# Nine-phase transformer with relative attention, attention blocks, feed-forward and expert layers

A Trainium2 kernel in raw Bass, and a series of changes to it. Each change is traced through the code, then its result is given.

The kernel runs nine phases over token tiles held in `X`, and `meet` joins the five engines after each phase. Within a phase, `walk` drives each engine's `step` with up to three parts: `head` prepares tile n + 2, `front` works on tile n + 1 and `back` finishes tile n, with double buffers chosen by `u` and `v`. In the first phase the tensor engine projects into PSUM banks 0 and 1, turns probabilities into context in banks 2 and 3, and forms scores in banks 4 to 7. The vector engine adds biases, takes row maxima and normalises, the scalar engine computes exponentials and drains the context banks, and the sync queue shifts the relative scores through DRAM. Counting semaphores, attached to the producing instructions, order all of this.

## The inputs

The reference program's inputs, by name, type and shape:

~~~text
x: float32 [64, 64, 128]
ctx_1024: float32 [64, 64, 128]
mask_BxSx1_ff1: float32 [64, 64, 1]
mask_BxSx1024_bf0: bool [64, 64, 128]
mask_Bx1xSxS2_if1: int32 [64, 1, 64, 64]
mask_Bx1xSxS2_ik0: int32 [64, 1, 64, 64]
L0_xattn_content_bias: float32 [16, 64]
L0_xattn_position_bias: float32 [16, 64]
L0_xattn_Wq: float32 [128, 1024]
L0_xattn_Wk: float32 [128, 1024]
L0_xattn_Wv: float32 [128, 1024]
L0_xattn_Wr: float32 [128, 1024]
L0_xattn_Wo: float32 [1024, 128]
L0_xattn_ln1_g: float32 [128]
L0_xattn_ln1_b: float32 [128]
L0_xattn_W1: float32 [128, 512]
L0_xattn_b1: float32 [512]
L0_xattn_W2: float32 [512, 128]
L0_xattn_b2: float32 [128]
L0_xattn_ln2_g: float32 [128]
L0_xattn_ln2_b: float32 [128]
L1_xattn_msa_Wv: float32 [8, 8]
L1_xattn_msa_Wk: float32 [8, 8]
L1_xattn_msa_Wq: float32 [8, 8]
L1_xattn_msa_Wo: float32 [128, 128]
L1_xattn_msa_bo: float32 [128]
L1_xattn_ca_Wv: float32 [8, 8]
L1_xattn_ca_Wk: float32 [8, 8]
L1_xattn_ca_Wq: float32 [8, 8]
L1_xattn_ca_Wo: float32 [128, 128]
L1_xattn_ca_bo: float32 [128]
L1_xattn_ff_W1: float32 [512, 128]
L1_xattn_ff_b1: float32 [512]
L1_xattn_ff_W2: float32 [128, 512]
L1_xattn_ff_b2: float32 [128]
L1_xattn_ln1_g: float32 [128]
L1_xattn_ln1_b: float32 [128]
L1_xattn_ln2_g: float32 [128]
L1_xattn_ln2_b: float32 [128]
L1_xattn_ln3_g: float32 [128]
L1_xattn_ln3_b: float32 [128]
L2_xattn_Wt: float32 [128, 128]
L2_xattn_bt: float32 [128]
L2_xattn_Wv: float32 [128, 128]
L2_xattn_bv: float32 [128]
L2_xattn_Wg: float32 [128, 256]
L2_xattn_bg: float32 [128]
L2_xattn_gamma: float32 [128]
L2_xattn_beta: float32 [128]
L3_xattn_sa_ln_g: float32 [128]
L3_xattn_sa_ln_b: float32 [128]
L3_xattn_sa_in_w: float32 [384, 128]
L3_xattn_sa_in_b: float32 [384]
L3_xattn_sa_out_w: float32 [128, 128]
L3_xattn_sa_out_b: float32 [128]
L3_xattn_ca_q_ln_g: float32 [128]
L3_xattn_ca_q_ln_b: float32 [128]
L3_xattn_ca_kv_ln_g: float32 [128]
L3_xattn_ca_kv_ln_b: float32 [128]
L3_xattn_ca_in_w: float32 [384, 128]
L3_xattn_ca_in_b: float32 [384]
L3_xattn_ca_out_w: float32 [128, 128]
L3_xattn_ca_out_b: float32 [128]
L3_xattn_moe_ln_g: float32 [128]
L3_xattn_moe_ln_b: float32 [128]
L3_xattn_router_w: float32 [8, 128]
L3_xattn_router_b: float32 [8]
L3_xattn_e_fc1_w: float32 [8, 512, 128]
L3_xattn_e_fc1_b: float32 [8, 512]
L3_xattn_e_fc2_w: float32 [8, 128, 512]
L3_xattn_e_fc2_b: float32 [8, 128]
~~~

## The kernel

This version passes the check below. Parts that the changes do not touch are left out, as marked.

~~~python
from contextlib import ExitStack
import numpy as np
import concourse.bass as bass
from concourse import mybir
F32 = mybir.dt.float32
BF16 = mybir.dt.bfloat16
U8 = mybir.dt.uint8
I32 = mybir.dt.int32
U32 = mybir.dt.uint32
ALU = mybir.AluOpType
ACT = mybir.ActivationFunctionType
AX = mybir.AxisListType
P = 128
S = 64
D = 128
H = 16
KL = 128
DK = 64
HD = D // H
FF = 512
FC = FF // P
NE = 8
QT = 4
EPS = 1e-5
MASKED = -1e20
LOWEST = -3e38
COLS = {}
# ... lines 28 to 32 left out
NCOLS = sum(n for _, n in COLS.values())
ROWS = ("ln01_g", "ln01_b", "l0_b2", "ln02_g", "ln02_b", "msa_bo", "ln11_g", "ln11_b", "ca1_bo", "ln12_g",
        "ln12_b", "l1_b2", "ln13_g", "ln13_b", "l2_g", "l2_b", "sa_bv", "sa_bo", "ca_bv", "ca_bo", "misc")
def wait(e, sem, value):
    if not (isinstance(value, int) and value <= 0):
        e.wait_ge(sem, value)
def wait_alone(e, sem, value):
    wait(e, sem, value)
    e.nop(nofuse=True)
def opening(k):
    return isinstance(k, int) and k == -1
def walk(e, units, step):
    step(-1, 0, True, False, False)
    step(-1, 1, True, True, False)
    with e.Fori(0, units // 2 - 1) as k:
        step(k, 0, True, True, True)
        step(k, 1, True, True, True)
    step(units // 2 - 1, 0, False, True, True)
    step(units // 2 - 1, 1, False, False, True)
def build(nc, a, out, phases=None):
    NB = a["x"].shape[0]
    NT = NB * S // P
    NQ = NT // QT
    ctx = ExitStack()
    with ctx:
        def sb(name, shape, dt=F32):
            return ctx.enter_context(nc.sbuf_tensor("sb_" + name, shape, dt))
        sems = {}
        def sem(name):
            if name not in sems:
                sems[name] = ctx.enter_context(nc.semaphore("is_" + name))
            return sems[name]
        PS = ctx.enter_context(nc.psum_tensor("PS", [P, 8, 512], F32))
        X = sb("X", [P, NT, D])
# ... lines 67 to 86 left out
        def col(name):
            at, n = COLS[name]
            return cols[:, at:at + n]
        def row(name):
            return rows[:, ROWS.index(name), :]
        taken = [0]
        def carve(shape, start=None):
            if start is not None:
                taken[0] = start
            n = int(np.prod(shape))
# ... lines 97 to 99 left out
            if len(shape) == 2:
                v = v.rearrange("p (a b) -> p a b", a=shape[0])
            elif len(shape) == 3:
                v = v.rearrange("p (a b c) -> p a b c", a=shape[0], b=shape[1])
            elif len(shape) == 4:
                v = v.rearrange("p (a b c d) -> p a b c d", a=shape[0], b=shape[1], c=shape[2])
            return v
        loads = [(cols[:, :], a["cols"]), (rows[:, :, :], a["rows"].partition_broadcast(P)),
                 (ident[:, :], a["ident"]), (token_mask[:, :], a["token_mask"]),
                 (w_l0ff1[:, :], a["l0_W1"]), (w_l0ff2[:, :, :], a["l0_W2"]),
                 (w_l1ff1[:, :], a["l1_W1"]), (w_l1ff2[:, :, :], a["l1_W2"]),
# ... lines 111 to 114 left out
        def meet(e, phase):
            e.drain().then_inc(sem("phase_done"), 1)
            e.wait_ge(sem("phase_done"), 5 * (phase + 1))
        QK, QR, VO = (tables[:, i] for i in range(3))
# ... lines 119 to 122 left out
        wr = carve((H, DK))
        peT = carve((KL,))
        rT = carve((H, KL))[0:DK]
        cbT = carve((H,))[0:DK]
        pbT = carve((H,))[0:DK]
        pb_wide = carve((H, P))[0:DK]
        key_bias = sb("key_bias", [P, H])
        rel_bias = sb("rel_bias", [P, H, KL])
        l0_loads = [(wqT, a["l0_WqT"]), (wkT, a["l0_WkT"]), (wvT, a["l0_WvT"]), (wo0, a["l0_Wo"]),
                    (wr, a["l0_Wr"]), (peT, a["peT"]), (cbT, a["l0_cb"]), (pbT, a["l0_pb"])]
        kv_tok = carve((2, 2, D), 0)
        kvT = carve((2, 2, 2, S))
        qkT = carve((2, H, S))
        rel_sb = carve((H, KL + 1))
        rel_shifted = carve((2, 8, KL))
        probs = carve((2, 2, 8, KL))
        probsT = carve((2, 8 * P))
        pkvT = carve((H, P))
        row_max = carve((2, 2, 8))
        neg_max = carve((2, 2, 8))
        row_sum = carve((2, 2, 8))
        row_inv = carve((2, 2, 8))
        mask8 = ctx.enter_context(nc.sbuf_tensor("mask8", [S, 2, 2, KL], U8))
        mask_bias = ctx.enter_context(nc.sbuf_tensor("mask_bias", [S, 2, 2, KL], BF16))
        scratch = nc.dram_tensor("rel_scratch", [2, H, S * (KL + 1)], F32, kind="Internal").ap()
        SCALE0 = float(DK) ** -0.5
        ctx_in, x_in = a["ctx"], a["x"]
        def use_head(m):
            return m if isinstance(m, int) and m < 2 else 9 * m
        def use_rel(m, g):
            return 2 + g if isinstance(m, int) and m == 0 else 9 * m + 1 + g
        def use_qk(m, g):
            return use_rel(m, g) + 4
        def l0_sync(e, c):
            for i, (dst, src) in enumerate(l0_loads):
# ... lines 158 to 164 left out
            def load_tokens(k, u, m):
                wait_alone(e, sem("l0_context_done"), 8 * (m - 1))
                wait_alone(e, sem("l0_mask_ready"), m - 1)
                e.dma_start(kv_tok[0:S, u], ctx_in[bass.ds(2 * m, 2)].rearrange("b s d -> s b d"))\
                    .then_inc(sem(f"l0_kv_loaded{u}"), 16)
                e.dma_start(kv_tok[S:P, u], x_in[bass.ds(2 * m, 2)].rearrange("b s d -> s b d"))\
                    .then_inc(sem(f"l0_kv_loaded{u}"), 16)
                e.dma_start(mask8[:, u], a["mask0"][bass.ds(2 * m, 2)].rearrange("b s k -> s b k"))\
                    .then_inc(sem(f"l0_mask_loaded{u}"), 16)
            def shift_relative(m):
                wait_alone(e, sem("l0_projections_drained"), use_rel(m, 3) + 1)
                wait_alone(e, sem("l0_rel_read"), 32 * m)
                for b in range(2):
                    e.dma_start(scratch[b].rearrange("h (q c) -> q h c", q=S), rel_sb[S * b:S * b + S])\
                        .then_inc(sem("l0_rel_written"), 16)
                wait_alone(e, sem("l0_rel_written"), 32 * m + 32)
                wait_alone(e, sem("l0_rows_done"), 4 * m)
                for hh in range(2):
                    src = scratch[:, :, S:S + S * KL].rearrange("b (n two) (q k) -> two q (b n) k", two=2, q=S)
                    e.dma_start(rel_shifted[S * hh:S * hh + S].rearrange("p b n k -> p (b n) k"), src[hh])\
                        .then_inc(sem("l0_rel_read"), 16)
            def step(k, u, head, front, back):
                n = 2 * k + u
                if head and opening(k):
                    load_tokens(k, u, n + 2)
                if front:
                    shift_relative(n + 1)
                if head and not opening(k):
                    load_tokens(k, u, n + 2)
            walk(e, NT, step)
        def l0_pool(e, c):
            e.memset(half_power[:, :], -0.5)
            e.wait_ge(sem("params_loaded"), 16 * len(loads))
            for i in range(2):
                e.tensor_copy(twice[:, S * i:S * i + S], ident[0:S, 0:S])
            meet(e, 0)
            e.memset(rel_sb[:, :, 0:1], 0.0).then_inc(sem("l0_rel_pad"), 1)
            def step(k, u, head, front, back):
                if head:
                    m = 2 * k + u + 2
                    e.wait_ge(sem(f"l0_mask_loaded{u}"), 16 * (k + 2))
                    wait_alone(e, sem("l0_rows_done"), 4 * (m - 1))
                    e.tensor_scalar(mask_bias[:, u], mask8[:, u], MASKED, None, ALU.mult)\
                        .then_inc(sem("l0_mask_ready"), 1)
            walk(e, NT, step)
        def l0_tensor(e, c):
            e.wait_ge(sem("l0_weights_loaded"), 16 * len(l0_loads))
            used = [0]
            def bank():
                n = used[0]
                used[0] += 1
                wait(e, sem("l0_table_drained"), n - 1)
                return PS[:, n % 2]
            e.wait_ge(sem("l0_pb_wide"), 1)
            for q in range(4):
                o = bank()
                for i in range(4):
                    h = 4 * q + i
                    ins = e.matmul(o[0:DK, i * KL:(i + 1) * KL], wr[:, h], peT, start=True, stop=True)
                ins.then_inc(sem("l0_table_done"), 1)
            o = bank()
            for h in range(H):
                ins = e.matmul(o[:, h:h + 1], wkT[:, h], cbT[:, h:h + 1], start=True, stop=True)
            ins.then_inc(sem("l0_table_done"), 1)
            e.wait_ge(sem("l0_table_drained"), 4)
            for left, right in ((wqT, wkT), (wvT, wo0), (wqT, rT), (pb_wide, rT)):
                for q in range(4):
                    o = bank()
                    for i in range(4):
                        h = 4 * q + i
                        ins = e.matmul(o[:, i * P:(i + 1) * P], left[:, h], right[:, h], start=True, stop=True)
                    ins.then_inc(sem("l0_table_done"), 1)
            meet(e, 0)
            def step(k, u, head, front, back):
                n = 2 * k + u
                m, v = n + 1, 1 - u
                if opening(k):
                    transpose_kv(k, u, n + 2)
                if front:
                    shift = 0 if opening(k) else u
                    e.wait_ge(sem("l0_projections_drained"), use_head(m) + 1)
                    for g in range(4):
                        wait(e, sem("l0_projections_drained"), use_rel(m, g) - 1)
                        e.matmul(PS[:, (shift + g) % 2], kvT[:, v, 1], QR[:, 4 * g:4 * g + 4],
                                 start=True, stop=True).then_inc(sem("l0_projected"), 1)
                    for g in range(4):
                        wait(e, sem("l0_projections_drained"), use_qk(m, g) - 1)
                        for i in range(4):
                            ins = e.matmul(PS[:, (shift + g) % 2, i * P:i * P + P], QK[:, 4 * g + i],
                                           kvT[:, v, 1], start=True, stop=True)
                        ins.then_inc(sem("l0_projected"), 1)
                if back:
                    def drained(j):
                        if j == 0:
                            wait(e, sem("l0_context_drained"), 8 * n)
                        elif j == 1:
                            wait(e, sem("l0_out_added"), n)
                        else:
                            wait(e, sem("l0_context_drained"), 8 * n + j - 1)
                        return PS[:, 2 + (u + j) % 2]
                    for b in range(2):
                        e.wait_ge(sem("l0_probs_ready"), 2 * n + b + 1)
                        for g in range(2):
                            o = drained(2 * b + g)
                            for i in range(4):
                                ins = e.transpose(o[:, i * P:i * P + P], probs[:, u, b, 4 * g + i], ident[:, :])
                            ins.then_inc(sem("l0_context_done"), 1)
                    for b in range(2):
                        for g in range(2):
                            o = drained(4 + 2 * b + g)
                            e.wait_ge(sem("l0_context_drained"), 8 * n + 2 * b + g + 1)
                            e.matmul(o, kv_tok[:, u, b], probsT[:, b, 512 * g:512 * g + 512], start=True, stop=True)\
                                .then_inc(sem("l0_context_done"), 1)
                    o = drained(8)
                    e.wait_ge(sem("l0_context_drained"), 8 * n + 8)
                    for h in range(H):
                        ins = e.matmul(o[:, 0:D], pkvT[:, h], VO[:, h], start=(h == 0), stop=(h == H - 1))
                    ins.then_inc(sem("l0_out_done"), 1)
                if front:
                    e.wait_ge(sem("l0_projections_drained"), use_qk(m, 3) + 1)
                    e.wait_ge(sem("l0_mask_ready"), m + 1)
                    for g in range(4):
                        b = g // 2
                        if g == 2 and head and not opening(k):
                            transpose_kv(k, u, n + 2)
                        o = PS[:, 4 + g]
                        wait(e, sem("l0_rows_done"), 4 * (m - 1) + g + 1)
                        e.matmul(o.rearrange("p (i k) -> p i k", i=4), twice[:, :],
                                 mask_bias[:, v, b].unsqueeze(1).to_broadcast([S, 4, KL]),
                                 start=True, stop=False, skip_group_check=True)
                        for i in range(4):
                            h = 8 * (g % 2) + 2 * i
                            ins = e.matmul(o[:, i * KL:i * KL + KL], qkT[:, b, h:h + 2],
                                           kvT[:, v, :, b], start=False, stop=(i == 3), skip_group_check=True)
                        ins.then_inc(sem("l0_scores_done"), 1)
            def transpose_kv(k, u, m):
                e.wait_ge(sem(f"l0_kv_loaded{u}"), 32 * (k + 2))
                wait(e, sem("l0_projections_drained"), use_head(m) - 1)
                for b in range(2):
                    ins = e.transpose(PS[:, u, b * P:b * P + P], kv_tok[:, u, b], ident[:, :])
                ins.then_inc(sem("l0_projected"), 1)
            walk(e, NT, step)
        def l0_vector(e, c):
            e.wait_ge(sem("l0_weights_loaded"), 16 * len(l0_loads))
            e.tensor_copy(pb_wide, pbT.unsqueeze(2).to_broadcast([DK, H, P])).then_inc(sem("l0_pb_wide"), 1)
            n = 0
            for q in range(4):
                e.wait_ge(sem("l0_table_done"), n + 1)
                e.tensor_copy(rT[:, 4 * q:4 * q + 4], PS[0:DK, n % 2].rearrange("p (i k) -> p i k", i=4))\
                    .then_inc(sem("l0_table_drained"), 1)
                n += 1
            e.wait_ge(sem("l0_table_done"), n + 1)
            e.tensor_copy(key_bias[:, :], PS[:, n % 2, 0:H]).then_inc(sem("l0_table_drained"), 1)
            n += 1
            for table in (QK, VO, QR, rel_bias):
                for q in range(4):
                    e.wait_ge(sem("l0_table_done"), n + 1)
                    e.tensor_copy(table[:, 4 * q:4 * q + 4], PS[:, n % 2].rearrange("p (i k) -> p i k", i=4))\
                        .then_inc(sem("l0_table_drained"), 1)
                    n += 1
            meet(e, 0)
            e.wait_ge(sem("l0_rel_pad"), 1)
            def keep_kvT(m, u):
                e.wait_ge(sem("l0_projected"), use_head(m) + 1)
                wait(e, sem("l0_scores_done"), 4 * (m - 1))
                e.tensor_copy(kvT[:, u], PS[:, u, 0:2 * KL].rearrange("p (b a k) -> p a b k", b=2, a=2))\
                    .then_inc(sem("l0_projections_drained"), 1)
            def step(k, u, head, front, back):
                n = 2 * k + u
                m, v = n + 1, 1 - u
                shift = 0 if opening(k) else u
                if opening(k):
                    keep_kvT(n + 2, u)
                if front:
                    wait(e, sem("l0_rel_written"), 32 * m)
                    for g in range(4):
                        e.wait_ge(sem("l0_projected"), use_rel(m, g) + 1)
                        e.tensor_tensor(rel_sb[:, 4 * g:4 * g + 4, 1:KL + 1],
                                        PS[:, (shift + g) % 2].rearrange("p (i k) -> p i k", i=4),
                                        rel_bias[:, 4 * g:4 * g + 4], ALU.add)\
                            .then_inc(sem("l0_projections_drained"), 1)
                if back:
                    for b in range(2):
                        e.wait_ge(sem("l0_exp_done"), 2 * n + b + 1)
                        e.reciprocal(row_inv[:, u, b], row_sum[:, u, b]).then_inc(sem("l0_inv_ready"), 1)
                    for b in range(2):
                        e.wait_ge(sem("l0_inv_ready"), 2 * n + b + 1)
                        e.tensor_tensor(probs[:, u, b], probs[:, u, b],
                                        row_inv[:, u, b].unsqueeze(2).to_broadcast([P, 8, KL]), ALU.mult)\
                            .then_inc(sem("l0_probs_ready"), 1)
                if front:
                    wait(e, sem("l0_scores_done"), 4 * m)
                    for g in range(4):
                        e.wait_ge(sem("l0_projected"), use_qk(m, g) + 1)
                        e.tensor_tensor(qkT[:, :, 4 * g:4 * g + 4].rearrange("p b i q -> p i b q"),
                                        PS[:, (shift + g) % 2].rearrange("p (i b q) -> p i b q", i=4, b=2),
                                        key_bias[:, 4 * g:4 * g + 4].unsqueeze(2).unsqueeze(3)
                                        .to_broadcast([P, 4, 2, S]), ALU.add)\
                            .then_inc(sem("l0_projections_drained"), 1)
                if back:
                    e.wait_ge(sem("l0_out_done"), n + 1)
                    xn = X[:, bass.ds(n, 1)].rearrange("p a d -> p (a d)")
                    e.tensor_tensor(xn, xn, PS[:, 2 + u, 0:D], ALU.add).then_inc(sem("l0_out_added"), 1)
                if front:
                    e.wait_ge(sem("l0_rel_read"), 32 * m + 32)
                    for g in range(4):
                        b = g // 2
                        wait_alone(e, sem("l0_scores_done"), 4 * m + g + 1)
                        for i in range(4):
                            hp = 4 * (g % 2) + i
                            ins = e.tensor_tensor_reduce(probs[:, v, b, hp], PS[:, 4 + g, i * KL:i * KL + KL],
                                                         rel_shifted[:, b, hp], 1.0, LOWEST, ALU.add, ALU.max,
                                                         row_max[:, v, b, hp:hp + 1])
                        ins.then_inc(sem("l0_rows_done"), 1)
                        if g % 2:
                            e.wait_ge(sem("l0_rows_done"), 4 * m + g + 1)
                            e.tensor_scalar(neg_max[:, v, b], row_max[:, v, b], -SCALE0, None, ALU.mult)\
                                .then_inc(sem("l0_max_ready"), 1)
                        if g == 1 and head and not opening(k):
                            keep_kvT(n + 2, u)
            walk(e, NT, step)
        def l0_scalar(e, c):
            meet(e, 0)
            def step(k, u, head, front, back):
                n = 2 * k + u
                if back:
                    for b in range(2):
                        for g in range(2):
                            j = 2 * b + g
                            e.wait_ge(sem("l0_context_done"), 8 * n + j + 1)
                            if j == 0:
                                wait(e, sem("l0_context_done"), 8 * n)
                            e.activation(probsT[:, b, 512 * g:512 * g + 512], PS[:, 2 + (u + j) % 2], ACT.Copy)\
                                .then_inc(sem("l0_context_drained"), 1)
                    wait(e, sem("l0_out_done"), n)
                    for b in range(2):
                        for g in range(2):
                            j = 4 + 2 * b + g
                            e.wait_ge(sem("l0_context_done"), 8 * n + j + 1)
                            e.activation(pkvT[:, 8 * g:8 * g + 8, S * b:S * b + S],
                                         PS[:, 2 + (u + j) % 2].rearrange("p (h q) -> p h q", h=8), ACT.Copy)\
                                .then_inc(sem("l0_context_drained"), 1)
                if front:
                    m, v = n + 1, 1 - u
                    for b in range(2):
                        e.wait_ge(sem("l0_max_ready"), 2 * m + b + 1)
                        for hp in range(8):
                            ins = e.activation(probs[:, v, b, hp], probs[:, v, b, hp], ACT.Exp,
                                               bias=neg_max[:, v, b, hp:hp + 1], scale=SCALE0,
                                               accum_out=row_sum[:, v, b, hp:hp + 1])
                        ins.then_inc(sem("l0_exp_done"), 1)
            walk(e, NT, step)
        y_tok = carve((2, D), 0)
        c_tok = carve((2, D))
        c_norm = carve((2, D))
        norm_a = carve((D,))
        norm_b = carve((D,))
        y_stats = carve((2, 6))
        c_stats = carve((2, 6))
        moments = carve((2, 2, 2))
        var_eps = carve((2, 2))
        inv_std = carve((2, 2))
        yT = carve((2, P))
        cT = carve((2, P))
        q_sb = carve((2, P))
        k_sb = carve((2, P))
        q_masked = carve((2, 2, 4, S))
        k_masked = carve((2, 2, 4, S))
# ... lines 433 to 439 left out
        mask_int = ctx.enter_context(nc.sbuf_tensor("mask_int", [S, 2, 2, S], I32))
        att_mask = ctx.enter_context(nc.sbuf_tensor("att_mask", [S, 2, 2, S], BF16))
        SCALE1, SCALE3 = float(D) ** -0.5, float(HD) ** -0.5
        ATT = [
# ... lines 444 to 452 left out
        def tile(t):
            return X[:, bass.ds(t, 1)].rearrange("p a d -> p (a d)")
        def att_sync(e, c):
            cross, masked = c["cross"], c["mask"]
            def step(k, u, head, front, back):
                m = 2 * k + u + 2
                if head and cross is not None:
                    if "cnorm" in c:
                        wait_alone(e, sem("att_c_normed"), m - 1)
                    else:
                        wait_alone(e, sem("att_transposed"), c["i"] * NT + m - 1)
                    e.dma_start(c_tok[:, u], ctx_in[bass.ds(2 * m, 2)].rearrange("b s d -> (b s) d"))\
                        .then_inc(sem(f"att_c_loaded{u}"), 16)
                if head and masked:
                    wait_alone(e, sem("att_mask_ready"), c["mi"] * NT + m - 1)
                    e.dma_start(mask_int[:, u], a[masked][bass.ds(2 * m, 2)].rearrange("b s k -> s b k"))\
                        .then_inc(sem(f"att_mask_loaded{u}"), 16)
            walk(e, NT, step)
        def att_pool(e, c):
            base = c["i"] * NT
            norm_cross = "cnorm" in c
            def step(k, u, head, front, back):
                n = 2 * k + u
                if front:
                    m, v = base + n + 1, 1 - u
                    e.wait_ge(sem("att_qk_kept"), m + 1)
                    wait(e, sem("att_scores_done"), 2 * (m - 1))
                    e.tensor_tensor(k_masked[:, v], k_sb[:, v].rearrange("p (b k) -> p b k", b=2).unsqueeze(2)
                                    .to_broadcast([P, 2, 4, S]),
                                    col("place").unsqueeze(1).unsqueeze(3).to_broadcast([P, 2, 4, S]), ALU.mult)\
                        .then_inc(sem("att_k_masked"), 1)
                if head:
                    m = base + n + 2
                    parts = 2 if norm_cross else 1
                    wait_alone(e, sem("att_moments"), m + 1)
                    e.tensor_scalar(var_eps[:, u, 0:parts], moments[:, u, 0:parts, 1], EPS, None, ALU.add)\
# ... lines 489 to 492 left out
                    if c["mask"]:
# ... lines 494 to 496 left out
                        wait_alone(e, sem("att_scores_done"), 2 * (m - 1))
                        e.tensor_scalar(att_mask[:, u], mask_int[:, u], 0.0, MASKED, ALU.is_equal, ALU.mult)\
                            .then_inc(sem("att_mask_ready"), 1)
                    e.wait_ge(sem("att_normed"), m + 1)
                    xn = tile(n + 2)
                    e.tensor_tensor(xn, xn if "pre" in c else y_tok[:, u], row(c["bias"]), ALU.add)\
                        .then_inc(sem("att_base_ready"), 1)
            walk(e, NT, step)
        def att_tensor(e, c):
# ... lines 506 to 509 left out
            def step(k, u, head, front, back):
                n = base + 2 * k + u
                if front:
# ... lines 513 to 515 left out
                    wait(e, sem("att_v_ready"), m)
                    src = yT if cross is None else cT
                    e.matmul(PS[:, 1, 0:P], wq, yT[:, v], start=True, stop=True)
                    e.matmul(PS[:, 1, P:2 * P], wk, src[:, v], start=True, stop=True)
# ... lines 520 to 524 left out
                if back:
                    for b in range(2):
                        e.wait_ge(sem("att_exp_done"), 2 * n + b + 1)
                        for i in range(4):
                            ins = e.transpose(PS[:, 4 + b, i * P:i * P + P], att_probs[:, u, b, 2 * i:2 * i + 2],
                                              ident[:, :])
                        ins.then_inc(sem("att_probsT_done"), 1)
                if front:
# ... lines 533 to 536 left out
                    for b in range(2):
                        wait(e, sem("att_shifted"), 2 * m + b - 1)
                        o = PS[:, 2 + b]
                        if c["mask"]:
                            e.matmul(o.rearrange("p (i k) -> p i k", i=8), twice[:, :],
                                     att_mask[:, v, b].unsqueeze(1).to_broadcast([S, 8, S]),
                                     start=True, stop=False, skip_group_check=True)
                        for g in range(2):
                            ins = e.matmul(o[:, 256 * g:256 * g + 256], q_masked[:, v, b, 2 * g:2 * g + 2],
                                           k_masked[:, v, b], start=not c["mask"], stop=True,
                                           skip_group_check=True)
                        ins.then_inc(sem("att_scores_done"), 1)
# ... lines 549 to 559 left out
                if back:
                    e.wait_ge(sem("att_ctx_ready"), n + 1)
                    wait_alone(e, sem("att_added"), n)
                    for b in range(2):
                        ins = e.transpose(PS[0:S, 7, P * b:P * b + P], att_ctx[:, b], ident[:, :])
                    ins.then_inc(sem("att_ctxT_done"), 1)
                if head:
                    e.wait_ge(sem("att_normed"), n + 3)
                    wait(e, sem("att_T_kept"), n + 2)
                    ins = e.transpose(PS[:, 0, 0:P], y_tok[:, u], ident[:, :])
                    if cross is not None:
                        if norm_cross:
                            e.wait_ge(sem("att_c_normed"), n - base + 3)
# ... lines 573 to 584 left out
        def att_vector(e, c):
# ... lines 586 to 595 left out
            def step(k, u, head, front, back):
# ... lines 597 to 632 left out
                if front:
                    for b in range(2):
# ... lines 635 to 638 left out
                        e.tensor_tensor(att_probs[:, v, b], s3, att_max[:, v, b].unsqueeze(2)
                                        .to_broadcast([P, 8, S]), ALU.subtract).then_inc(sem("att_shifted"), 1)
                if back:
                    e.wait_ge(sem("att_pv_done"), n + 1)
                    pv = PS[:, 6, 0:16 * (HD + 1)].rearrange("p (b i w) -> p b i w", b=2, w=HD + 1)
                    e.reciprocal(den_inv, pv[:, :, :, HD]).then_inc(sem("att_den_ready"), 1)
                    e.wait_ge(sem("att_den_ready"), n + 1)
                    wait(e, sem("att_ctxT_done"), n)
                    e.tensor_tensor(att_ctx, pv[:, :, :, 0:HD], den_inv.unsqueeze(3).to_broadcast([P, 2, 8, HD]),
                                    ALU.mult).then_inc(sem("att_ctx_ready"), 1)
                if head:
                    m = n + 2
# ... lines 651 to 654 left out
                    if "pre" in c:
                        if norm_cross:
                            e.tensor_scalar(c_norm[:, u], c_tok[:, u], moments[:, u, 1, 0:1], inv_std[:, u, 1:2],
                                            ALU.subtract, ALU.mult).then_inc(sem("att_c_normed"), 1)
                        e.tensor_scalar(y_tok[:, u], tile(m - base), mean, inv_std[:, u, 0:1],
                                        ALU.subtract, ALU.mult).then_inc(sem("att_normed"), 1)
                    else:
                        e.scalar_tensor_tensor(norm_a, tile(m - base), mean, row(c["g"]), ALU.subtract, ALU.mult)\
# ... lines 663 to 732 left out
        def tiles(m):
            return X[:, bass.ds(QT * m, QT)]
        def quad_norm_pool(e, base, k, u):
            m = base + 2 * k + u + 2
            wait_alone(e, sem("quad_moments"), m + 1)
            e.tensor_scalar(q_var_eps[:, u], q_moments[:, u, :, 1], EPS, None, ALU.add).then_inc(sem("quad_var_eps"), 1)
            wait_alone(e, sem("quad_var_eps"), m + 1)
            e.tensor_tensor(q_inv_std[:, u], q_var_eps[:, u], half_power[:, :], ALU.pow)\
                .then_inc(sem("quad_inv_std"), 1)
        def quad_moments_vector(e, base, k, u):
            m = base + 2 * k + u + 2
            for t in range(QT):
                ins = e.bn_stats(q_stats[:, u, t], X[:, bass.ds(QT * (m - base) + t, 1)].rearrange("p a d -> p (a d)"))
            ins.then_inc(sem("quad_stats"), 1)
            wait_alone(e, sem("quad_stats"), m + 1)
            for t in range(QT):
                ins = e.bn_aggr(q_moments[:, u, t], q_stats[:, u, t])
            ins.then_inc(sem("quad_moments"), 1)
# ... lines 751 to 777 left out
        def quad_transpose_tensor(e, base, k, u):
            m = base + 2 * k + u + 2
            e.wait_ge(sem("quad_normed"), m + 1)
            wait(e, sem("quad_T_kept"), m)
            for t in range(QT):
                ins = e.transpose(PS[:, 0, P * t:P * t + P], q_tok[:, u, t], ident[:, :])
            ins.then_inc(sem("quad_transposed"), 1)
        def quad_keep_scalar(e, base, k, u, gb=None):
            m = base + 2 * k + u + 2
            e.wait_ge(sem("quad_transposed"), m + 1)
            if gb:
                ins = e.activation(qT[:, u], PS[:, 0], ACT.Identity, bias=col(gb[1]), scale=col(gb[0]))
            else:
                ins = e.activation(qT[:, u], PS[:, 0], ACT.Copy)
            ins.then_inc(sem("quad_T_kept"), 1)
        ff_h = carve((2, FC, QT * P), quad_end)
        FFN = [dict(i=0, q=0, w1=w_l0ff1, w2=w_l0ff2, b1="l0_b1", b2="l0_b2", norm=("ln01_g", "ln01_b"), masked=True),
               dict(i=1, q=1, w1=w_l1ff1, w2=w_l1ff2, b1="l1_b1", b2="l1_b2", norm=("ln12_g", "ln12_b"), masked=False)]
        def ff_pool(e, c):
            def step(k, u, head, front, back):
                if head:
                    m = 2 * k + u + 2
                    quad_norm_pool(e, c["q"] * NQ, k, u)
                    e.wait_ge(sem("quad_normed"), c["q"] * NQ + m + 1)
                    e.tensor_tensor(tiles(m), q_tok[:, u], row(c["b2"]).unsqueeze(1).to_broadcast([P, QT, D]), ALU.add)\
                        .then_inc(sem("ff_base_ready"), 1)
            walk(e, NQ, step)
# ... lines 805 to 827 left out
            def step(k, u, head, front, back):
                n = c["i"] * NQ + 2 * k + u
                if head:
                    quad_moments_vector(e, base, k, u)
                    quad_norm_vector(e, base, k, u, c["norm"], c["masked"], sem("ff_base_ready"))
                if back:
                    e.wait_ge(sem("ff_out_done"), n + 1)
                    e.wait_ge(sem("ff_base_ready"), n + 1)
                    xs = tiles(n - c["i"] * NQ)
                    e.tensor_tensor(xs, xs, PS[:, 5 + u].rearrange("p (t d) -> p t d", t=QT), ALU.add)\
                        .then_inc(sem("ff_added"), 1)
            walk(e, NQ, step)
        def ff_scalar(e, c):
            def step(k, u, head, front, back):
                n = c["i"] * NQ + 2 * k + u
                if front:
                    m, v = n + 1, 1 - u
                    wait(e, sem("ff_out_done"), m - 1)
                    for f in range(FC):
                        e.wait_ge(sem("ff_h_done"), FC * m + f + 1)
                        e.activation(ff_h[:, v, f], PS[:, 1 + f], ACT.Relu, bias=col(c["b1"])[:, f:f + 1])\
                            .then_inc(sem("ff_h_ready"), 1)
                if head:
                    wait(e, sem("ff_h_done"), FC * (n + 1))
                    quad_keep_scalar(e, c["q"] * NQ, k, u)
            walk(e, NQ, step)
        NBU = QT * P // S
# ... lines 855 to 872 left out
        LQ = 2
        def l2_pool(e, c):
            def step(k, u, head, front, back):
                n = 2 * k + u
                if head:
                    quad_norm_pool(e, LQ * NQ, k, u)
                if back:
                    wait_alone(e, sem("l2_f_moments"), n + 1)
                    e.tensor_scalar(f_var_eps, f_moments[:, :, 1], EPS, None, ALU.add).then_inc(sem("l2_f_var_eps"), 1)
                    wait_alone(e, sem("l2_f_var_eps"), n + 1)
                    e.tensor_tensor(f_inv_std, f_var_eps, half_power[:, :], ALU.pow).then_inc(sem("l2_f_inv_std"), 1)
            walk(e, NQ, step)
# ... lines 885 to 912 left out
        def l2_vector(e, c):
            e.memset(ones, 1.0).then_inc(sem("l2_ones"), 1)
            e.tensor_scalar(neg_bg, col("bg"), -1.0, None, ALU.mult).then_inc(sem("l2_neg_bg"), 1)
            e.wait_ge(sem("l2_vis_kept"), 2)
            chain = [0]
            def step(k, u, head, front, back):
# ... lines 919 to 921 left out
                if front:
# ... lines 923 to 936 left out
                    e.wait_ge(sem("l2_sum_ready"), m + 1)
                    e.reciprocal(l2_inv, l2_sum).then_inc(sem("l2_inv_ready"), 1)
                    e.wait_ge(sem("l2_inv_ready"), m + 1)
                    e.tensor_tensor(weight, weight, wide(l2_inv), ALU.mult).then_inc(sem("l2_weight_ready"), 1)
                    e.wait_ge(sem("l2_weight_ready"), m + 1)
                    e.tensor_tensor(part, weight, of_unit(vis_gate), ALU.mult).then_inc(sem("l2_part_ready"), 1)
                    e.tensor_tensor(wv, weight, of_unit(vis), ALU.mult).then_inc(sem("l2_wv_ready"), 1)
                    e.wait_ge(sem("l2_part_ready"), m + 1)
                    e.wait_ge(sem("l2_gate_done"), m + 1)
# ... lines 946 to 949 left out
                    e.wait_ge(sem("l2_gate_den"), m + 1)
                    e.reciprocal(tv, part).then_inc(sem("l2_gate_ready"), 1)
                    e.wait_ge(sem("l2_gate_ready"), m + 1)
                    e.wait_ge(sem("l2_wv_ready"), m + 1)
                    e.tensor_tensor(part, tv, wv, ALU.mult).then_inc(sem("l2_gated"), 1)
                    e.wait_ge(sem("l2_gated"), m + 1)
                    wait(e, sem("l2_f_transposed"), m - 1)
# ... lines 957 to 1017 left out
        MQ = 3
        def moe_pool(e, c):
            def step(k, u, head, front, back):
                if head:
                    quad_norm_pool(e, MQ * NQ, k, u)
            walk(e, NQ, step)
# ... lines 1024 to 1035 left out
                def up(x):
                    for f in range(FC):
                        if x:
                            e.wait_ge(sem("moe_h_ready"), (n * NE + x - 1) * FC + f + 1)
                        e.matmul(PS[:, 2 + f], w_e1[:, x, P * f:P * f + P], qT[:, u], start=True, stop=True)\
                            .then_inc(sem("moe_h_done"), 1)
                def down(x):
                    e.wait_ge(sem("moe_h_ready"), (n * NE + x + 1) * FC)
                    wait(e, sem("moe_added"), n * NE + max(x - 1, 0))
                    for t in range(QT):
                        for f in range(FC):
                            ins = e.matmul(PS[:, 6 + x % 2, D * t:D * t + D], e_h[:, x % 2, f, P * t:P * t + P],
                                           w_e2[:, x, f], start=(f == 0), stop=(f == FC - 1))
                    ins.then_inc(sem("moe_down_done"), 1)
# ... lines 1050 to 1067 left out
        def moe_vector(e, c):
            def step(k, u, head, front, back):
# ... lines 1070 to 1073 left out
                if front:
# ... lines 1075 to 1098 left out
                    e.wait_ge(sem("moe_den_ready"), m + 1)
                    e.reciprocal(gates[:, 0], gap_den).then_inc(sem("moe_gate0_ready"), 1)
                    e.wait_ge(sem("moe_gate0_ready"), m + 1)
                    e.tensor_tensor(gates[:, 1], gap_exp, gates[:, 0], ALU.mult).then_inc(sem("moe_gate1_ready"), 1)
                    e.wait_ge(sem("moe_hits_ready"), m + 1)
                    e.wait_ge(sem("moe_gate1_ready"), m + 1)
# ... lines 1105 to 1153 left out
        def moe_sync(e, c):
            def step(k, u, head, front, back):
                n = 2 * k + u
                if back:
                    wait_alone(e, sem("moe_added"), (n + 1) * NE)
                    e.dma_start(out[bass.ds(NBU * n, NBU)].rearrange("(t b) s d -> (b s) t d", b=2), tiles(n))\
                        .then_inc(sem(f"out_written{u}"), 16)
            walk(e, NQ, step)
        L0 = dict(sync=l0_sync, gpsimd=l0_pool, tensor=l0_tensor, vector=l0_vector, scalar=l0_scalar)
        AT = dict(sync=att_sync, gpsimd=att_pool, tensor=att_tensor, vector=att_vector, scalar=att_scalar)
        FN = dict(gpsimd=ff_pool, tensor=ff_tensor, vector=ff_vector, scalar=ff_scalar)
        L2 = dict(gpsimd=l2_pool, tensor=l2_tensor, vector=l2_vector, scalar=l2_scalar)
        MOE = dict(sync=moe_sync, gpsimd=moe_pool, tensor=moe_tensor, vector=moe_vector, scalar=moe_scalar)
        PHASES = [(L0, None), (FN, FFN[0]), (AT, ATT[0]), (AT, ATT[1]), (FN, FFN[1]), (L2, None), (AT, ATT[2]),
                  (AT, ATT[3]), (MOE, None)]
        if phases is not None:
            PHASES = [PHASES[i] for i in phases]
        block = ctx.enter_context(nc.Block())
        @block.sync
        def _(e):
            for n, (kind, c) in enumerate(PHASES):
                if "sync" in kind:
                    kind["sync"](e, c)
                meet(e, n + 1)
            if "out_written0" in sems:
                for u in range(2):
                    e.wait_ge(sem(f"out_written{u}"), 16 * NQ // 2)
            else:
                e.dma_start(out.rearrange("(t b) s d -> (b s) t d", b=2), X[:, :, :]).then_inc(sem("out_written"), 16)
                e.wait_ge(sem("out_written"), 16)
        @block.gpsimd
        def _(e):
            for n, (kind, c) in enumerate(PHASES):
                if "gpsimd" in kind:
                    kind["gpsimd"](e, c)
                meet(e, n + 1)
        @block.tensor
        def _(e):
            for n, (kind, c) in enumerate(PHASES):
                kind["tensor"](e, c)
                meet(e, n + 1)
        @block.vector
        def _(e):
            for n, (kind, c) in enumerate(PHASES):
                kind["vector"](e, c)
                meet(e, n + 1)
        @block.scalar
        def _(e):
            for n, (kind, c) in enumerate(PHASES):
                kind["scalar"](e, c)
                meet(e, n + 1)
def lay_out(i):
    c = np.ascontiguousarray
    f = {k: np.asarray(v) for k, v in i.items()}
    T = {}
    NB = f["x"].shape[0]
# ... lines 1210 to 1227 left out
    def blocks(w):
        o = np.zeros((D, D), np.float32)
        for h in range(H):
            o[HD * h:HD * h + HD, HD * h:HD * h + HD] = w.T
        return o
    def out_rows(w):
        return c(w.T.reshape(2, 2, 4, HD, D).transpose(0, 2, 3, 1, 4).reshape(S, 2, D))
# ... lines 1235 to 1274 left out
def kernel(**inputs):
    import concourse.bacc as _bacc
    from concourse.bass_utils import run_bass_kernel_spmd as _run
    T = lay_out(inputs)
    nc = _bacc.Bacc("TRN2", target_bir_lowering=False, num_devices=1)
    a = {n: nc.dram_tensor(n, v.shape, mybir.dt.from_np(v.dtype), kind="ExternalInput").ap() for n, v in T.items()}
    out = nc.dram_tensor("out_0_dram", T["x"].shape, F32, kind="ExternalOutput").ap()
    build(nc, a, out)
    r = _run(nc, [T], core_ids=[0])
    return r.results[0]["out_0_dram"]
~~~

## The check

Each version is built for the chip and then run in the instruction-level simulator with its race detector on. The run must end, and the outputs must be finite and agree with the reference within bounds. A version can fail by a data race (a PSUM bank conflict among them), a semaphore race, a deadlock, NaN or inf, wrong values, a read of memory that it has not written, or a refusal by the build. The simulator fills memory that was never written with NaN and refuses most reads of bytes that still belong to an earlier tile.

## Change 1, to the kernel above

~~~diff
--- before.py
+++ after.py
@@ -335,23 +335,27 @@
                 shift = 0 if opening(k) else u
                 if opening(k):
                     keep_kvT(n + 2, u)
+                def normalise(b):
+                    e.wait_ge(sem("l0_exp_done"), 2 * n + b + 1)
+                    e.reciprocal(row_inv[:, u, b], row_sum[:, u, b]).then_inc(sem("l0_inv_ready"), 1)
+                    e.wait_ge(sem("l0_inv_ready"), 2 * n + b + 1)
+                    e.tensor_tensor(probs[:, u, b], probs[:, u, b],
+                                    row_inv[:, u, b].unsqueeze(2).to_broadcast([P, 8, KL]), ALU.mult)\
+                        .then_inc(sem("l0_probs_ready"), 1)
                 if front:
                     wait(e, sem("l0_rel_written"), 32 * m)
                     for g in range(4):
+                        if g == 2 and back:
+                            normalise(0)
                         e.wait_ge(sem("l0_projected"), use_rel(m, g) + 1)
                         e.tensor_tensor(rel_sb[:, 4 * g:4 * g + 4, 1:KL + 1],
                                         PS[:, (shift + g) % 2].rearrange("p (i k) -> p i k", i=4),
                                         rel_bias[:, 4 * g:4 * g + 4], ALU.add)\
                             .then_inc(sem("l0_projections_drained"), 1)
                 if back:
-                    for b in range(2):
-                        e.wait_ge(sem("l0_exp_done"), 2 * n + b + 1)
-                        e.reciprocal(row_inv[:, u, b], row_sum[:, u, b]).then_inc(sem("l0_inv_ready"), 1)
-                    for b in range(2):
-                        e.wait_ge(sem("l0_inv_ready"), 2 * n + b + 1)
-                        e.tensor_tensor(probs[:, u, b], probs[:, u, b],
-                                        row_inv[:, u, b].unsqueeze(2).to_broadcast([P, 8, KL]), ALU.mult)\
-                            .then_inc(sem("l0_probs_ready"), 1)
+                    if not front:
+                        normalise(0)
+                    normalise(1)
                 if front:
                     wait(e, sem("l0_scores_done"), 4 * m)
                     for g in range(4):
~~~

The change puts the softmax normalisation of one half in `normalise(b)` and, in a step with both front and back, issues `normalise(0)` between the second and third `rel_sb` additions. Two things are to be checked: whether `l0_exp_done` can reach `2 * n + 1` without any `rel_sb` addition still to come, and whether `l0_inv_ready` and `l0_probs_ready` count half 0 before half 1 in every step.

The exponentials of tile n, half 0, wait on the scalar engine for `l0_max_ready` at 2n + 1. The vector engine gives that count with `neg_max` at `g` = 1 of its preceding step. Ahead of them in the same scalar step stand only the drains of tile n - 1. The vector engine has already passed `e.wait_ge(sem("l0_out_done"), n + 1)` for that tile, and the tensor engine gives that count only after all eight drains. At tile 0 there are no earlier drains. So `l0_exp_done` reaches 2n + 1 while the additions for `g` = 2 and 3 are unissued.

With front and back, `normalise(0)` raises both counters to 2n + 1 and `normalise(1)` raises them to 2n + 2. The last step has no front and takes `if not front:`; the opening steps have no back. Each multiply waits for its own reciprocal, and the halves of `row_inv` are disjoint. Slot `u` returns two tiles later, after an `l0_out_done` wait whose count follows the transposes that awaited both multiplies.

Verdict: it passes the check.

Result: the version passed the check.

## Change 2, on top of change 1

~~~diff
--- before.py
+++ after.py
@@ -240,13 +240,31 @@
                 m, v = n + 1, 1 - u
                 if opening(k):
                     transpose_kv(k, u, n + 2)
-                if front:
-                    shift = 0 if opening(k) else u
+                shift = 0 if opening(k) else u
+                if front:
                     e.wait_ge(sem("l0_projections_drained"), use_head(m) + 1)
                     for g in range(4):
                         wait(e, sem("l0_projections_drained"), use_rel(m, g) - 1)
                         e.matmul(PS[:, (shift + g) % 2], kvT[:, v, 1], QR[:, 4 * g:4 * g + 4],
                                  start=True, stop=True).then_inc(sem("l0_projected"), 1)
+                def drained(j):
+                    if j == 0:
+                        wait(e, sem("l0_context_drained"), 8 * n)
+                    elif j == 1:
+                        wait(e, sem("l0_out_added"), n)
+                    else:
+                        wait(e, sem("l0_context_drained"), 8 * n + j - 1)
+                    return PS[:, 2 + (u + j) % 2]
+                def transpose_probs(b):
+                    e.wait_ge(sem("l0_probs_ready"), 2 * n + b + 1)
+                    for g in range(2):
+                        o = drained(2 * b + g)
+                        for i in range(4):
+                            ins = e.transpose(o[:, i * P:i * P + P], probs[:, u, b, 4 * g + i], ident[:, :])
+                        ins.then_inc(sem("l0_context_done"), 1)
+                if back:
+                    transpose_probs(0)
+                if front:
                     for g in range(4):
                         wait(e, sem("l0_projections_drained"), use_qk(m, g) - 1)
                         for i in range(4):
@@ -254,24 +272,10 @@
                                            kvT[:, v, 1], start=True, stop=True)
                         ins.then_inc(sem("l0_projected"), 1)
                 if back:
-                    def drained(j):
-                        if j == 0:
-                            wait(e, sem("l0_context_drained"), 8 * n)
-                        elif j == 1:
-                            wait(e, sem("l0_out_added"), n)
-                        else:
-                            wait(e, sem("l0_context_drained"), 8 * n + j - 1)
-                        return PS[:, 2 + (u + j) % 2]
-                    for b in range(2):
-                        e.wait_ge(sem("l0_probs_ready"), 2 * n + b + 1)
-                        for g in range(2):
-                            o = drained(2 * b + g)
-                            for i in range(4):
-                                ins = e.transpose(o[:, i * P:i * P + P], probs[:, u, b, 4 * g + i], ident[:, :])
-                            ins.then_inc(sem("l0_context_done"), 1)
-                    for b in range(2):
-                        for g in range(2):
-                            o = drained(4 + 2 * b + g)
+                    transpose_probs(1)
+                    for g in range(2):
+                        for b in range(2):
+                            o = drained(4 + 2 * g + b)
                             e.wait_ge(sem("l0_context_drained"), 8 * n + 2 * b + g + 1)
                             e.matmul(o, kv_tok[:, u, b], probsT[:, b, 512 * g:512 * g + 512], start=True, stop=True)\
                                 .then_inc(sem("l0_context_done"), 1)
@@ -401,9 +405,9 @@
                             e.activation(probsT[:, b, 512 * g:512 * g + 512], PS[:, 2 + (u + j) % 2], ACT.Copy)\
                                 .then_inc(sem("l0_context_drained"), 1)
                     wait(e, sem("l0_out_done"), n)
-                    for b in range(2):
-                        for g in range(2):
-                            j = 4 + 2 * b + g
+                    for g in range(2):
+                        for b in range(2):
+                            j = 4 + 2 * g + b
                             e.wait_ge(sem("l0_context_done"), 8 * n + j + 1)
                             e.activation(pkvT[:, 8 * g:8 * g + 8, S * b:S * b + S],
                                          PS[:, 2 + (u + j) % 2].rearrange("p (h q) -> p h q", h=8), ACT.Copy)\
~~~

The change moves the transposes of `probs` half 0 ahead of the QK projections and makes `g` the outer loop where `pkvT` is produced and drained. Two things are to be checked: whether `l0_probs_ready` can reach `2 * n + 1` before the QK projections are issued, and whether each `drained(j)` and `l0_context_drained` wait covers the bank and the `probsT` slice its matmul uses.

Each relative matmul waits for `use_rel(m, g) - 1`, the drain two uses earlier, so of this step's additions the fourth needs only those up to `g` = 1. All four are issued before the tensor engine parks on `l0_probs_ready` at 2n + 1. After addition 1 the vector engine runs `normalise(0)`, which needs `l0_exp_done` at 2n + 1; those exponentials await `l0_max_ready` from the vector engine's preceding step. No QK projection of this step is in that chain. QK `g` = 0 then needs addition 2, and `g` = 2 needs the first `qkT` addition, behind `normalise(1)`, which needs no QK result either.

The banks alternate as `PS[:, 2 + (u + j) % 2]`. For `j` of 2 or more, `drained(j)` waits for 8n + j - 1, which includes drain j - 2 of the same bank. For `j` = 0, 8n covers the previous tile's drain 7; for `j` = 1, `l0_out_added` at n covers its output. Slice (b, g) of `probsT` is drain 2b + g, exactly the count 8n + 2b + g + 1 awaited. Both engines use `4 + 2 * g + b`, so each drain reads its matmul's bank.

Verdict: it passes the check.

Result: the version passed the check.

## Change 3, on top of change 2

~~~diff
--- before.py
+++ after.py
@@ -240,8 +240,8 @@
                 m, v = n + 1, 1 - u
                 if opening(k):
                     transpose_kv(k, u, n + 2)
-                shift = 0 if opening(k) else u
-                if front:
+                if front:
+                    shift = 0 if opening(k) else u
                     e.wait_ge(sem("l0_projections_drained"), use_head(m) + 1)
                     for g in range(4):
                         wait(e, sem("l0_projections_drained"), use_rel(m, g) - 1)
@@ -280,8 +280,9 @@
                             e.matmul(o, kv_tok[:, u, b], probsT[:, b, 512 * g:512 * g + 512], start=True, stop=True)\
                                 .then_inc(sem("l0_context_done"), 1)
                     o = drained(8)
-                    e.wait_ge(sem("l0_context_drained"), 8 * n + 8)
                     for h in range(H):
+                        if h % 8 == 0:
+                            e.wait_ge(sem("l0_context_drained"), 8 * n + 6 + h // 4)
                         ins = e.matmul(o[:, 0:D], pkvT[:, h], VO[:, h], start=(h == 0), stop=(h == H - 1))
                     ins.then_inc(sem("l0_out_done"), 1)
                 if front:
~~~

The change moves the assignment of `shift` under the first `if front:` and splits the wait before the output matmuls into one per eight heads. Two things are to be checked: whether `shift` is bound on every path of `step` that reads it, and whether `l0_context_drained` at each new count means that the eight heads of `pkvT` read next are written for both values of `b`.

`shift` is read in `PS[:, (shift + g) % 2]` of the relative loop and in `PS[:, (shift + g) % 2, i * P:i * P + P]` of the QK loop. Both loops stand under `if front:`, and the first of those blocks assigns the name. `drained` and `transpose_probs` use `u`, `transpose_kv` uses `PS[:, u, b * P:b * P + P]`, and the scores use `PS[:, 4 + g]`. The first and last calls in `walk` have front False and reach no read, so every path that reads `shift` has bound it.

The scalar engine raises `l0_context_drained` eight times per tile. Four `probsT` drains bring it to 8n + 4. The `pkvT` drains follow `j = 4 + 2 * g + b`: heads 0 to 7 finish at 8n + 5 and 8n + 6, heads 8 to 15 at 8n + 7 and 8n + 8. The new waits are 8n + 6 at `h` = 0 and 8n + 8 at `h` = 8. The Trainium skill's PSUM page states that ScalarE's queue is strict FIFO and that engine-attached increments fire on completion, so both values of `b` are written. `drained(8)` still waits for 8n + 7, which includes drain 6 of the bank it returns; drain 7, which may still run, reads the other bank and writes heads 8 to 15.

Verdict: it passes the check.

Result: the version passed the check.

## Change 4, on top of change 2

~~~diff
--- before.py
+++ after.py
@@ -280,8 +280,9 @@
                             e.matmul(o, kv_tok[:, u, b], probsT[:, b, 512 * g:512 * g + 512], start=True, stop=True)\
                                 .then_inc(sem("l0_context_done"), 1)
                     o = drained(8)
-                    e.wait_ge(sem("l0_context_drained"), 8 * n + 8)
                     for h in range(H):
+                        if h % 8 == 0:
+                            e.wait_ge(sem("l0_context_drained"), 8 * n + 6 + h // 4)
                         ins = e.matmul(o[:, 0:D], pkvT[:, h], VO[:, h], start=(h == 0), stop=(h == H - 1))
                     ins.then_inc(sem("l0_out_done"), 1)
                 if front:
~~~

The change replaces the single `l0_context_drained` wait before the output matmuls with one wait ahead of each group of eight heads. Two things are to be checked: whether the count awaited at `h == 0` covers both writes into `pkvT[:, 0:8]`, and whether the bank from `drained(8)` is one that the scalar engine has finished reading when the first output matmul writes it.

The writes into `pkvT[:, 0:8]` are the scalar drains with `g` = 0, numbered `j = 4 + 2 * g + b`, hence 4 and 5. Four `probsT` drains precede them, so they raise `l0_context_drained` to 8n + 5 and 8n + 6. At `h` = 0 the wait is 8n + 6 + 0, which includes both; at `h` = 8 it is 8n + 6 + 2 = 8n + 8, after drains 6 and 7 have written heads 8 to 15.

`drained(8)` returns bank 2 + (u + 8) % 2 = 2 + u, last filled for `j` = 6. Its `else` branch waits for 8n + 7, which is the completion of drain 6, so the bank has been read before the first output matmul. Of this tile's drains only drain 7 can still run: it reads the other bank of the pair and writes `pkvT` heads 8 to 15, which the first eight matmuls do not touch. The Trainium skill's PSUM page confines collisions to the same bank and quadrant. The sixteen matmuls still form one group, started at `h == 0`, with nothing else written to that bank between them.

Verdict: it passes the check.

Result: the version passed the check.
